# A change to a kernel

A Trainium2 kernel in raw Bass. Each change is traced through the code before it is run; then its result is given, and at the end why.

## The kernel

This version passes the check below. Parts that the changes do not touch are left out, as marked.

~~~python
import math
from contextlib import ExitStack
import numpy as np
import concourse.bass as bass
from concourse import mybir
F32 = mybir.dt.float32
F32R = mybir.dt.float32r
U8 = mybir.dt.uint8
I32 = mybir.dt.int32
ALU = mybir.AluOpType
ACT = mybir.ActivationFunctionType
AX = mybir.AxisListType
P = 128
B, S, C = 4, 512, 512
CV = 256
TOK = B * S
NT = TOK // P
TT = S // P
# ... lines 19 to 24 left out
EARLY_KEYS = GROUPS // 2
# ... lines 26 to 62 left out
def ln_stat_buffers(sb, sem):
# ... lines 64 to 67 left out
    R.rstd = sb("ln_rstd", [P, NT], F32)
# ... lines 69 to 84 left out
def ln_gpsimd(pool, R, shift=None):
# ... lines 86 to 88 left out
    def rstd(b):
        t = slice(TT * b, TT * b + TT)
        pool.wait_ge(R.stats_done, TT * (b + 1))
        ch.link(pool.tensor_scalar(R.veps[:, t], R.mv[:, t, 1], EPS, None, ALU.add))
        last = pool.tensor_tensor(R.rstd[:, t], R.veps[:, t], R.mhalf[:], ALU.pow)
        if shift is not None:
            ch.link(last)
            ch.link(pool.tensor_tensor(shift[:, t], R.mv[:, t, 0], R.rstd[:, t], ALU.mult))
            last = pool.tensor_scalar(shift[:, t], shift[:, t], -1.0, None, ALU.mult)
        last.then_inc(R.rstd_ready, 1)
        R.pool_links = ch.n
    return rstd
def ln_vector(dve, R, x, dst, bank, stored=None):
# ... lines 102 to 106 left out
    def norm(t):
# ... lines 108 to 115 left out
        dve.tensor_scalar(xn[:], x[:, t, :], R.mv[:, t, 0:1], R.rstd[:, t:t + 1], ALU.subtract,
# ... lines 117 to 135 left out
def program(nc, io):
# ... lines 137 to 143 left out
    with ExitStack() as top:
        G = Bag()
        sb, _, sem = scope(nc, top, "moe")
        G.moe_ln = ln_stat_buffers(sb, sem)
        sb, _, _ = scope(nc, top, "route")
        G.slot_token = sb("slot_token", [P, TABLE], I32)
        G.pos = [sb(f"slot{k}", [P, NT], I32) for k in range(2)]
        G.weight = [sb(f"weight{k}", [P, NT], F32) for k in range(2)]
        G.tile_expert = sb("tile_expert", [P, TILES], I32)
        G.sig = sb("shared_gate", [P, NT], F32)
        G.any_key = sb("any_key", [P, B], F32)
        x = top.enter_context(nc.sbuf_tensor("x", [P, NT, C], F32, align_bytes=ROW))
        ident = top.enter_context(nc.sbuf_tensor("ident", [P, P], F32, align_bytes=ROW))
        G.x, G.ident, G.ident_t = x, ident[:], ident
        G.had_dram, G.fold_dram = had_dram, fold_dram
        G.xn_dram, G.y_dram, G.k_dram, G.v_dram = xn_dram, y_dram, k_dram, v_dram
        with ExitStack() as moe:
# ... lines 161 to 170 left out
            G.ctx_ready = sem("ctx_ready")
# ... lines 172 to 199 left out
    G.x0h, G.x0l = (sb(f"xT_first_{n}", [P, KC, S], F32R) for n in ("hi", "lo"))
    G.w01h, G.w01l = (sb(f"w_first_{n}", [P, 2 * WSLICE], F32R) for n in ("hi", "lo"))
    ln_buffers(sb, sem, [G.rows[:, i * C:(i + 1) * C] for i in range(2 * SUBS)], G.moe_ln, (None, None))
    G.w_hi, G.w_ready = sem("w_hi"), sem("w_ready")
    G.raw_loaded = [sem(f"raw_loaded{j}") for j in range(GROUP)]
    G.xn_stored = [sem(f"xn_stored{i}") for i in range(2 * SUBS)]
# ... lines 206 to 228 left out
def channel_attention(nc, io, G):
# ... lines 230 to 232 left out
    STAGES, PER = 4, EARLY_KEYS
    KEYS_AFTER_SCORES = {-1: (0,), 0: (1,), 1: (2,), 2: (4,), 3: (7,), 4: (10,), 6: (11,), 7: (13,), 8: (15,)}
    KEYS_AT_END = {1: (3,), 2: (5, 6), 3: (8, 9), 6: (12,), 7: (14,)}
    KEYS = B * PER
# ... lines 237 to 240 left out
    with ExitStack() as ctx:
# ... lines 242 to 252 left out
        stages = G.weights[:, 2 * KV * S:2 * KV * S + STAGES * S].rearrange("p (k n) -> p k n", k=STAGES)
        wkr = stages[:, 0:KV, :]
        wkh, wkl = (sb(f"wk_{n}", [P, KV, PER * D], F32R) for n in ("hi", "lo"))
# ... lines 256 to 261 left out
        had = sb("h128", [P, P], F32)
# ... lines 263 to 281 left out
        key_stored = [sem(f"key_stored{i}") for i in range(STAGES)]
        M = Bag()
        M.wk_loaded = sem("wk_loaded")
        M.zeros_ready = sem("zeros_ready")
        M.wk_hi = sem("wk_hi")
        M.wk_ready = sem("wk_ready")
        M.key_done = sem("key_done")
        M.key_out = sem("key_out")
        M.ident_loaded = sem("ident_loaded")
        M.small_loaded = sem("small_loaded")
        M.const_loaded = sem("const_loaded")
        M.w_hi = sem("w_hi")
        M.w_ready = sem("w_ready")
        M.ctx_hi = sem("ctx_hi")
        M.ctx_ready = sem("ctx_ready")
        M.had_ready = sem("had_ready")
        M.qk_done = sem("qk_done")
        M.qk_hi = sem("qk_hi")
        M.qk_ready = sem("qk_ready")
        M.s_done = sem("s_done")
        M.max_ready = sem("max_ready")
        M.exp_done = sem("exp_done")
        M.norm_ready = sem("norm_ready")
        M.a_turned = sem("a_turned")
        M.a_hi = sem("a_hi")
        M.a_ready = sem("a_ready")
        M.x_done = sem("x_done")
        M.x_added = sem("x_added")
        M.chain = sem("chain")
        M.wd_scaled = sem("wd_scaled")
        M.wd_hi = sem("wd_hi")
        M.wd_ready = sem("wd_ready")
        M.wd_done = sem("wd_done")
        M.wd_out = sem("wd_out")
        G.used_sems = range(first_sem.num, M.wd_out.num + 1)
        G.last_sum = psA
# ... lines 318 to 329 left out
        with nc.Block() as block:
            @block.sync
            def _(sp):
                def load_ctx(b):
                    if b >= 2:
                        sp.wait_ge(M.ctx_ready, b - 1)
# ... lines 336 to 340 left out
                for b in range(B):
                    sp.dma_start(x[:, TT * b:TT * b + TT, :],
                                 io["x"][b].rearrange("(t p) c -> p t c", p=P)).then_inc(x_loaded[b], 16)
                    if b == 0:
                        at = KC * HPG * D
                        for k in range(KV):
                            sp.dma_start(wkr[:, k, :].rearrange("p (g d) -> p g d", g=PER),
                                         io["xa_w"][0:PER, :, at + k * D:at + (k + 1) * D].rearrange("g p d -> p g d")
                                         ).then_inc(M.wk_loaded, 16)
                        sp.dma_start(had[:], io["h128"]).then_inc(M.const_loaded, 16)
                        sp.dma_start(wdp[:], io["wscale_dp"].partition_broadcast(P)).then_inc(M.const_loaded, 16)
# ... lines 352 to 354 left out
                def store_key(u):
                    b, g = divmod(u, PER)
                    sp.wait_ge(M.key_out, u + 1)
                    sp.dma_start(G.k_dram[g * B + b], stages[:, u % STAGES, :]).then_inc(key_stored[u % STAGES], 16)
# ... lines 359 to 362 left out
                for n in range(NF):
# ... lines 364 to 366 left out
                    if n in SHARED_STEPS:
                        sp.wait_ge(M.ctx_ready, B)
                        if n != SHARED_STEPS[0]:
                            for i in range(STAGES):
                                sp.wait_ge(key_stored[i], 16 * (KEYS // STAGES))
                        j = SHARED_STEPS.index(n)
# ... lines 373 to 382 left out
            def _(pool):
                rstd = ln_gpsimd(pool, R)
                def ctx_low(b):
                    pool.wait_ge(M.ctx_hi, b + 1)
                    pool.wait_ge(M.ctx_ready, b)
                    pool.tensor_tensor(ctxl[b][:], ctxr[b % 2][:], f32(ctxh[b][:]),
                                       ALU.subtract).then_inc(M.ctx_ready, 1)
# ... lines 390 to 400 left out
                rstd(0)
                ctx_low(1)
                for i in range(NF + WD_LAG):
# ... lines 404 to 407 left out
                    if i == 0:
                        pool.wait_ge(M.const_loaded, 32)
                    if i < NF:
                        scale_wd(i)
                    if tt == 1 and b + 1 < B:
                        rstd(b + 1)
                    if i in CTX_STEPS:
                        ctx_low(CTX_STEPS.index(i) + 2)
# ... lines 416 to 420 left out
            def _(act):
                high = ln_scalar(act, R, xT_slot, lambda t: psT)
                next_high = ln_scalar(act, G.moe_ln, first_xT(G), next_bank)
                def key_copy(u):
                    act.wait_ge(M.key_done, u + 1)
                    if u >= STAGES:
                        act.wait_ge(key_stored[u % STAGES], 16 * (u // STAGES))
                    elif u < KV:
                        act.wait_ge(M.wk_ready, 1)
                    act.activation(stages[:, u % STAGES, :], key_bank(u)[:], ACT.Copy).then_inc(M.key_out, 1)
# ... lines 431 to 471 left out
                for i in range(NF + WD_LAG):
# ... lines 473 to 498 left out
                    if i == 0:
                        act.wait_ge(M.const_loaded, 32)
                        act.activation(hadr[:], had[:], ACT.Copy).then_inc(M.had_ready, 1)
                    if n >= 1:
                        wd_out(n - 1)
                    if i in CTX_STEPS:
                        ctx_high(CTX_STEPS.index(i) + 2)
# ... lines 506 to 511 left out
            def _(dve):
# ... lines 513 to 547 left out
                dve.tensor_tensor(ctxl[0][:], ctxr[0][:], f32(ctxh[0][:]), ALU.subtract).then_inc(M.ctx_ready, 1)
# ... lines 549 to 595 left out
            def _(pe):
                turn_x = ln_tensor(pe, R, ident, lambda t: psT)
                next_turn = ln_tensor(pe, G.moe_ln, ident, next_bank)
                def qk(b):
                    pe.wait_ge(M.ctx_ready, b + 1)
# ... lines 601 to 608 left out
                def key(u, i):
                    b, g = divmod(u, PER)
                    pe.wait_ge(M.ctx_ready, b + 1)
# ... lines 612 to 696 left out
def shared_expert(nc, io, G):
# ... lines 698 to 702 left out
    with ExitStack() as ctx:
# ... lines 704 to 721 left out
        M = Bag()
        M.w_hi, M.w_ready, raw_loaded, xn_stored = G.w_hi, G.w_ready, G.raw_loaded, G.xn_stored
        M.fold_loaded = sem("fold_loaded")
        M.fold_stored = sem("fold_stored")
        M.gate_done = sem("gate_done")
        M.up_done = sem("up_done")
        M.silu_done = sem("silu_done")
        M.hidden_steps = sem("hidden_steps")
        M.hidden_ready = sem("hidden_ready")
        M.hidden_free = sem("hidden_free")
        M.y_added = sem("y_added")
        M.const_loaded = sem("const_loaded")
        M.stored = sem("stored")
        M.prep = sem("prep")
        M.prep_pool = sem("prep_pool")
        M.prep_pe = sem("prep_pe")
        M.prep_act = sem("prep_act")
# ... lines 739 to 783 left out
        M.routed = sem("routed")
        M.counted = sem("counted")
        M.route_chain = sem("route_chain")
        M.counts_ready = sem("counts_ready")
        M.hot_ready = sem("hot_ready")
        M.table_summed = sem("table_summed")
        M.table_taken = sem("table_taken")
        G.shared_sems = range(M.gate_done.num, M.table_taken.num + 1)
        WEIGHT_PARTS = ((NG - 1) * GC + LAST) * 3
        FIRST_STEPS, FIRST_TURN = (B * LAST - 3, B * LAST - 2), B * LAST - 2
        G.last_y = psY
        G.first = Bag()
        def flat(t):
            return t[:].rearrange("p k n -> p (k n)")
        G.first.w = [(whi[3][:, 0:HALF], wlo[3][:, 0:HALF]), (flat(G.x0h)[:, 0:HALF], flat(G.x0l)[:, 0:HALF])]
        G.first.x = [R.xTl[:, k, 0:KC * SLOTS].rearrange("p (k n) -> p k n", k=KC) for k in (1, 2)]
# ... lines 800 to 822 left out
        with nc.Block() as block:
            @block.sync
            def _(sp):
                sp.dma_start(gr[:], io["router"]).then_inc(M.const_loaded, 16)
                sp.dma_start(consts[:], io["route_consts"].partition_broadcast(P)).then_inc(M.const_loaded, 16)
                sp.dma_start(sums[:], io["sums"]).then_inc(M.const_loaded, 16)
# ... lines 829 to 843 left out
            def _(pool):
                rstd = ln_gpsimd(pool, R, None)
                pool.iota(counts[:, 0:P], pattern=[[1, P]], base=0, channel_multiplier=0).then_inc(M.counts_ready, 1)
                pool.iota(counts[:, P:], pattern=[[P, NT]], base=0, channel_multiplier=1).then_inc(M.counts_ready, 1)
                for b in range(1, B):
                    rstd(b)
# ... lines 850 to 871 left out
            def _(act):
# ... lines 873 to 878 left out
                act.wait_ge(M.const_loaded, 48)
# ... lines 880 to 893 left out
                def body(g, gc, which):
                    for s in range(B * gc):
# ... lines 896 to 913 left out
                        if which == "last" and s in FIRST_STEPS:
                            first_high(FIRST_STEPS.index(s))
# ... lines 916 to 927 left out
            def _(dve):
# ... lines 929 to 1086 left out
                def body(g, gc, which):
# ... lines 1088 to 1096 left out
                    for s in range(B * gc):
# ... lines 1098 to 1123 left out
                        if which == "last":
                            tabulate(s)
                            if s in FIRST_STEPS:
                                first_low(FIRST_STEPS.index(s))
# ... lines 1128 to 1143 left out
            def _(pe):
# ... lines 1145 to 1220 left out
                def body(g, gc, which):
                    for s in range(B * gc):
                        if which == "middle" and s == COUNT_STEP + 1:
                            pe.wait_ge(M.routed, 3)
                        if which == "last" and s - 1 in FILL_STEPS:
                            pe.wait_ge(M.table_taken, FILL_STEPS.index(s - 1) + 1)
# ... lines 1227 to 1232 left out
                        if which == "last" and s in FILL_STEPS:
                            fill_table(FILL_STEPS.index(s), g * STEPS + s)
# ... lines 1235 to 1241 left out
    def __init__(self, j, it=0):
        r, q = divmod(j, 3)
        opening = isinstance(it, int) and it == 0 and j < 3
        self.j, self.it = j, it
# ... lines 1246 to 1263 left out
def load_expert(sp, io, G, t, raw, gate_loaded=None):
# ... lines 1265 to 1279 left out
def sparse_experts(nc, io, G):
    GATE, UP, DOWN = 0, KC * F_MOE, 2 * KC * F_MOE
    widths = [min(P, F_MOE - f * P) for f in range(FCH)]
    with ExitStack() as ctx:
# ... lines 1284 to 1301 left out
        M = Bag()
        gu_loaded, down_loaded, rows_loaded = G.gate_up_loaded, G.down_loaded, G.rows_loaded
        y_stored = G.y_stored
        M.mask_loaded = sem("mask_loaded")
        M.second_gate_loaded = sem("second_gate_loaded")
        M.tail_added = sem("tail_added")
        M.gu_hi = sem("gate_up_hi")
        M.gu_ready = sem("gate_up_ready")
        M.down_hi = sem("down_hi")
        M.down_ready = sem("down_ready")
        M.turned = sem("turned")
        M.x_hi = sem("x_hi")
        M.x_ready = sem("x_ready")
        M.h_done = sem("h_done")
        M.silu_done = sem("silu_done")
        M.prod_done = sem("prod_done")
        M.hT_done = sem("hidden_turned")
        M.hidden_hi = sem("hidden_hi")
        M.hidden_ready = sem("hidden_ready")
        M.y_done = sem("y_done")
        M.y_copied = sem("y_copied")
# ... lines 1323 to 1336 left out
        def at_least(eng, s, v):
            if not isinstance(v, int) or v > 0:
                eng.wait_ge(s, v)
        LAST = LAST_TILE
        G.raw_wkv = raw[1 - LAST.p]
        late_hidden = xh[1 - LAST.p][:].rearrange("p k n -> p (k n)")
        last_hh, last_hl = (late_hidden[:, i * FCH * P:(i + 1) * FCH * P].rearrange("p (f n) -> p f n", f=FCH)
                            for i in range(2))
        def small_hidden(t):
            return (last_hh, last_hl) if isinstance(t.n, int) and t.n == LAST.n else (hh[:, :, 0:P], hl[:, :, 0:P])
        ALL_SUBS = LAST.subs_before + LAST.subs
        G.last_row, G.last_bank = ysb[0], psY[0]
        with nc.Block() as block:
            @block.sync
            def _(sp):
                load_expert(sp, io, G, FIRST_TILE.after(1), raw[1], M.second_gate_loaded)
                sp.dma_start(mask8[:], io["mask"].partition_broadcast(P)).then_inc(M.mask_loaded, 16)
                sp.sem_clear(G.used_sems)
                def store_y(t):
                    for u in range(t.subs):
                        sp.wait_ge(M.y_copied, t.subs_before + SUBS + u + 1)
                        sp.dma_start(G.y_dram[bass.ds((t.block + u) * P, P), :], ysb[u][:]).then_inc(y_stored[u], 16)
                def body(t, which):
                    if not isinstance(t.n, int) or t.n + 2 < TILES:
                        sp.wait_ge(M.down_ready, t.n + 1)
                        load_expert(sp, io, G, t.after(2), raw[t.p])
                    elif t.n + 2 == TILES:
                        sp.wait_ge(M.turned, t.subs_before + t.subs)
                        load_context(sp, io, G, 0, 0)
                        sp.wait_ge(M.gu_ready, 2 * (t.n + 1))
                        sp.wait_ge(M.down_ready, t.n + 1)
                        load_wkv(sp, io, G)
# ... lines 1369 to 1374 stand in the diff
            @block.gpsimd
            def _(pool):
                for j in range(3, TILES + 1):
                    pool.wait_ge(M.turned, Tile(j - 1).subs_before)
                    gather_rows(pool, G, Tile(j))
                context_low(pool, G, 0)
            @block.scalar
            def _(act):
                def split_gate_up(t, halves=(0, 1)):
                    for a, b in [((GATE, UP), (UP, DOWN))[n] for n in halves]:
                        if a == GATE and second(t):
                            act.wait_ge(M.second_gate_loaded, 16)
                        else:
                            act.wait_ge(gu_loaded[t.p], (t.n + 2 - t.p) * 8)
                        act.activation(whi[t.p][:, a:b], raw[t.p][:, a:b], ACT.Copy).then_inc(M.gu_hi, 1)
                def split_down(t):
                    act.wait_ge(down_loaded[t.p], (t.n + 2 - t.p) * 8)
                    act.activation(whi[t.p][:, DOWN:], raw[t.p][:, DOWN:], ACT.Copy).then_inc(M.down_hi, 1)
                def turned_high(t):
                    for u in range(t.subs):
                        act.wait_ge(M.turned, t.subs_before + u + 1)
                        act.activation(xh[t.p][:, :, turned_columns(u)], psT[u][:].rearrange("p (k n) -> p k n", k=KC),
                                       ACT.Copy).then_inc(M.x_hi, 1)
                def copy_y(t, subs=None):
                    for u in subs or range(t.subs):
                        act.wait_ge(M.y_done, t.subs_before + u + 1)
                        at_least(act, y_stored[u], 16 * (t.bigs if u else t.n))
                        act.activation(ysb[u][:], psY[u][:], ACT.Copy).then_inc(M.y_copied, 1)
                def hidden_high(t):
                    act.wait_ge(M.hT_done, t.smalls + 1)
                    if t.j != LAST.j:
                        act.wait_ge(M.y_done, t.subs_before)
# ... lines 1407 to 1451 left out
            def _(dve):
                def split_gate_up(t, halves=(0, 1)):
                    for n in halves:
                        a, b = ((GATE, UP), (UP, DOWN))[n]
                        dve.wait_ge(M.gu_hi, t.n * 2 + n + 1)
                        dve.tensor_tensor(wlo[t.p][:, a:b], raw[t.p][:, a:b], f32(whi[t.p][:, a:b]), ALU.subtract).then_inc(M.gu_ready, 1)
# ... lines 1458 to 1470 left out
                dve.sem_inc(M.gu_ready, 2)
# ... lines 1472 to 1519 left out
            def _(pe):
# ... lines 1521 to 1572 left out
                def body(t, which):
                    pe.wait_ge(M.gu_ready, t.n * 2 + 2)
# ... lines 1575 to 1603 left out
def load_q(sp, io, G, g):
    n = KC * HPG * D
    sp.dma_start(G.weights[:, 0:n], io["xa_w"][g, :, 0:n]).then_inc(G.q_loaded, 16)
# ... lines 1607 to 1609 left out
def load_context(sp, io, G, b, i):
    sp.dma_start(context_buffer(G, i), io["ctxT"][b]).then_inc(G.ctx_loaded[i], 16)
# ... lines 1612 to 1615 left out
def context_low(pool, G, b):
    raw = context_buffer(G, b % 2).rearrange("p k n -> p (k n)")
    pool.wait_ge(G.ctx_hi, b + 1)
    pool.tensor_tensor(G.kvl[b % 2][:], raw, f32(G.kvh[b % 2][:]), ALU.subtract).then_inc(G.ctx_ready, 1)
def cross_attention(nc, io, G, L):
# ... lines 1621 to 1624 left out
    LAG = 8
    with ExitStack() as ctx:
# ... lines 1627 to 1630 left out
        LATE_KEYS = GROUPS - EARLY_KEYS
# ... lines 1632 to 1637 left out
        STAGES = len(stage)
# ... lines 1639 to 1658 left out
        L.first_gate, L.last_sums = psP[1], psO
# ... lines 1660 to 1666 left out
        M = Bag()
        kv_loaded = [sem(f"kv_loaded{i}") for i in range(2)]
        kv_stored = [sem(f"kv_stored{i}") for i in range(STAGES)]
        M.y_taken = sem("y_taken")
        M.row_copied = sem("row_copied")
        M.y_chain = sem("y_chain")
        M.o_loaded = sem("o_loaded")
        M.wkv_ready = sem("wkv_ready")
        M.kv_done = sem("kv_done")
        M.kv_out = sem("kv_out")
        M.kv_hi = sem("kv_hi")
        M.kv_ready = sem("kv_ready")
        M.q_hi = sem("q_hi")
        M.q_ready = sem("q_ready")
        M.wo_hi = sem("wo_hi")
        M.wo_ready = sem("wo_ready")
        M.proj_done = sem("proj_done")
        M.proj_hi = sem("proj_hi")
        M.proj_ready = sem("proj_ready")
        M.s_done = sem("s_done")
        M.max_ready = sem("max_ready")
        M.exp_done = sem("exp_done")
        M.inv_ready = sem("inv_ready")
        M.norm_even = sem("norm_even")
        M.norm_odd = sem("norm_odd")
        M.p_turned = sem("p_turned")
        M.pt_hi = sem("pt_hi")
        M.pt_ready = sem("pt_ready")
        M.o_done = sem("o_done")
        M.x_added = sem("x_added")
        M.chain = sem("chain")
        def ln_bank(t):
            return (psT + psO)[t % 4]
        def out_buf(b, h):
            return 2 if h == 1 else b % 2
        PER = 2 * TT + LATE_KEYS
        KVS = B * PER
# ... lines 1704 to 1709 stand in the diff
        def kv_unit(n):
            b, m = divmod(n, PER)
            if m < TT:
                return b, "v", (m, 0)
            if m < TT + LATE_KEYS:
                return b, "k", EARLY_KEYS + m - TT
            return b, "v", (m - TT - LATE_KEYS, 1)
        def kv_bank(n):
            if n >= AFTER_Q:
                return psP[n % 2]
            return psS[n % 2] if n >= BEFORE_Q - 4 else (psS + psP)[n % 4]
        def turned_after(n):
            return TURNS_AT.index(n) if n in TURNS_AT else None
        def turn_before(n):
            return max(turned_after(m) for m in range(n) if turned_after(m) is not None)
        def stored(eng, n):
            eng.wait_ge(kv_stored[n % STAGES], 16 * (n // STAGES + 1))
        FIRST_Q, SECOND_Q = Place(0, 1), Place(1, 0)
        FINAL_PV = Place(1 + 4 * (LASTU // 2) + 2, 0)
        def last_pv(pair, h, end):
            n = 1 if end and h == 1 else 2 * h
            return Place(1 + 4 * pair + n, n % 2)
        def next_q(pair, h):
            return Place(1 + 4 * pair + 1 + 2 * h, 1)
        def at_least(eng, s, v):
            if not isinstance(v, int) or v > 0:
                eng.wait_ge(s, v)
        def head_rows(w, h):
            return w[:, h * C:(h + 1) * C]
        def of_head(w, h):
            return w.rearrange("p (k n) -> p k n", k=KC)[:, :, h * D:(h + 1) * D]
        def groups(eng, body):
            body(0, "first")
            with repeat(nc, eng, 1, GROUPS - 1) as g:
                body(g, "middle")
            body(GROUPS - 1, "last")
        def units(g, which):
            for ul in range(UNITS):
                left = UNITS - 1 - ul if which == "last" else UNITS
                yield ul, ul // HPG, ul % HPG, g * B + ul // HPG, g * UNITS + ul, g * TILES + TT * ul, left
        def halves(g, ul, tt):
            return g * (TILES // 2) + (TT * ul + tt) // 2
        with nc.Block() as block:
            @block.sync
            def _(sp):
# ... lines 1755 to 1766 stand in the diff
                    sp.dma_start(raw[:, S:].rearrange("p (t d) -> p t d", t=TT),
                                 G.v_dram[b, :, :, bass.ds(g * D, D)].rearrange("t p d -> p t d")).then_inc(done, 16)
                def load_o(g):
                    sp.wait_ge(M.q_ready, g * HPG + HPG)
                    sp.dma_start(ro, io["xa_w"][g, :, NQ + NKV:]).then_inc(M.o_loaded, 16)
                def next_kv(pair, g, b):
                    sp.wait_ge(M.kv_ready, pair + 1)
                    load_kv(pair + 2, g + (b + 2) // B, (b + 2) % B)
                for n in range(KVS):
                    b, kind, at = kv_unit(n)
# ... lines 1777 to 1782 stand in the diff
                        sp.wait_ge(G.ctx_ready, 3)
                        load_kv(0, 0, 0)
                for n in range(KVS - STAGES, KVS):
                    stored(sp, n)
                sp.wait_ge(G.ctx_ready, B)
# ... lines 1788 to 1793 stand in the diff
                load_down(sp, G, L, 0)
                next_kv(0, 0, 0)
                with repeat(nc, sp, 1, GROUPS) as g:
                    sp.wait_ge(M.wo_ready, g * HPG + 1)
                    load_q(sp, io, G, g)
                    for b in range(1, B):
                        next_kv((g - 1) * B + b, g - 1, b)
                    next_kv(g * B, g, 0)
                    load_o(g)
                next_kv((GROUPS - 1) * B + 1, GROUPS - 1, 1)
                sp.wait_ge(M.wo_ready, GROUPS * HPG + 1)
                load_gate_up(sp, io, G, L, 1)
            @block.gpsimd
            def _(pool):
                rstd = ln_gpsimd(pool, R, shift)
                def kv_low(pair, b):
                    pool.wait_ge(M.kv_hi, pair + 1)
                    pool.tensor_tensor(kvl[b % 2][:], rawkv[b % 2], f32(kvh[b % 2][:]), ALU.subtract).then_inc(M.kv_ready, 1)
                def gather_y(t):
                    if t >= RING:
                        pool.wait_ge(M.y_taken, t - RING + 1)
                    for k in range(2):
                        pool.indirect_dma_start(
                            out=y_rows[t % RING][k], out_offset=None, in_=G.y_dram,
                            in_offset=bass.IndirectOffsetOnAxis(ap=G.pos[k][:, t:t + 1], axis=0)).then_inc(y_loaded[t % RING], 16)
                context_low(pool, G, 1)
# ... lines 1820 to 1829 stand in the diff
                def body(g, which):
                    for b in range(B):
                        if not (which == "last" and b == B - 1):
                            if which == "last" and b == B - 2:
                                next_rstd(0)
                                pool.wait_ge(L.const_loaded, 48)
                                row_fly(pool, L, 0)
                            kv_low(g * B + b + 1, (b + 1) % B)
                next_rstd = ln_gpsimd(pool, L.R, L.shift)
                groups(pool, body)
                for t in range(1, TT):
                    row_fly(pool, L, t)
                next_rstd(1)
                for t in range(TT, TT + 2):
                    row_fly(pool, L, t)
            @block.scalar
            def _(act):
                def kv_high(loads, b):
                    act.wait_ge(kv_loaded[b % 2], 32 * loads)
                    act.activation(kvh[b % 2][:], rawkv[b % 2], ACT.Copy).then_inc(M.kv_hi, 1)
                def kv_copy(n):
                    b, kind, at = kv_unit(n)
                    act.wait_ge(M.kv_done, n + 1)
                    if n == 1:
                        act.wait_ge(M.wkv_ready, 1)
                    if n >= STAGES:
                        stored(act, n - STAGES)
                    scale = some[:, b:b + 1] if kind == "v" else 1.0
                    act.activation(stage[n % STAGES][:], kv_bank(n)[:], ACT.Copy, scale=scale).then_inc(M.kv_out, 1)
                def split_q(g, h):
                    act.wait_ge(G.q_loaded, 16 * (g + 1))
                    act.activation(of_head(wqh[:], h), of_head(rq, h), ACT.Copy).then_inc(M.q_hi, 1)
# ... lines 1862 to 1870 left out
                                   accum_out=tot[:, slot:slot + 1]).then_inc(M.exp_done, 1)
                def normalise(n, slot):
                    act.wait_ge(M.inv_ready, n + 1)
                    act.activation(prob[slot][:], prob[slot][:], ACT.Copy, scale=inv[:, slot:slot + 1]).then_inc(M.norm_odd, 1)
                def turned_high(i, tt):
                    act.wait_ge(M.p_turned, i + 1)
                    act.activation(PTh[:, :, tt * P:(tt + 1) * P], psT[tt % 2][:].rearrange("p (k n) -> p k n", k=TT),
                                   ACT.Copy).then_inc(M.pt_hi, 1)
                act.wait_ge(G.y_stored[0], 16 * LAST_TILE.n)
                act.activation(G.last_row[:], G.last_bank[:], ACT.Copy).then_inc(M.row_copied, 1)
                act.activation(idle[:, 0:1], ident[:, 0:1], ACT.Exp)
                act.wait_ge(G.wk_loaded, 16 * KV)
                act.activation(wkh, rw[:, 0:NK], ACT.Copy).then_inc(G.wkv_hi, 1)
                high = ln_scalar(act, R, xT_tile(R), ln_bank)
                def norm(t):
                    if t % TT == 0:
                        act.wait_ge(R.rstd_ready, t // TT + 1)
                    if t >= 2:
                        act.wait_ge(R.xn_turned, t - 1)
                    act.activation(R.xn[t % 2][:], x[:, t, :], ACT.Identity, bias=shift[:, t:t + 1],
                                   scale=R.rstd[:, t:t + 1]).then_inc(R.xn_ready, 1)
                for n in range(KVS):
                    kv_copy(n)
                    if n == FIRST_TURN - 1:
                        norm(0)
                        norm(1)
                    if n % PER == PER - 1 and n // PER + 2 < B:
                        act.wait_ge(M.kv_done, n + 1)
                        context_high(act, G, n // PER + 2)
                    t = turned_after(n)
                    if t is not None:
# ... lines 1902 to 1908 stand in the diff
                        kv_high(1, 0)
                    if n == BEFORE_Q - 1:
                        act.wait_ge(M.y_taken, NT)
                        proj_high(FIRST_Q, qh[0])
                        proj_high(SECOND_Q, qh[1])
                    if n == AFTER_Q:
                        exp(0, 0)
                        exp(1, 1)
                        normalise(0, 1)
                    if n == AFTER_Q + 2:
                        exp(2, 2)
                def body(g, which):
                    for ul, b, h, pair, u, i, left in units(g, which):
                        has_pv = not (which == "first" and ul == 0)
                        def beside(at):
                            if which != "last":
                                return
                            if at == (4, 0):
                                act.wait_ge(L.const_loaded, 48)
                                act.activation(L.hadr[:], L.had[:], ACT.Copy).then_inc(L.had_ready, 1)
                                row_norm(act, G, L, 0)
                            if at == (4, 1):
                                row_norm(act, G, L, 1)
                            if at == (5, 1):
                                u_high(act, L, 0, psO[1])
                                row_norm(act, G, L, 2)
                            if at == (5, 3):
                                u_high(act, L, 1, psO[0])
                            if at == (6, 0):
                                row_norm(act, G, L, 3)
                            if at == (6, 1):
# ... lines 1940 to 1994 left out
                        if ul == UNITS - 3 and which != "last":
                            act.wait_ge(M.proj_done, next_q(pair, 0).n + 1)
                            split_q(g + 1, 0)
                        if ul == UNITS - 2 and which != "last":
                            act.wait_ge(M.proj_done, next_q(pair - 1, 1).n + 1)
                            split_q(g + 1, 1)
# ... lines 2001 to 2008 left out
            def _(dve):
                def split_q(g, h):
                    dve.wait_ge(M.q_hi, g * HPG + h + 1)
                    dve.tensor_tensor(of_head(wql[:], h), of_head(rq, h), f32(of_head(wqh[:], h)),
                                      ALU.subtract).then_inc(M.q_ready, 1)
# ... lines 2014 to 2027 left out
                def invert(i, slot):
                    dve.wait_ge(M.exp_done, i + 1)
                    return dve.reciprocal(inv[:, slot:slot + 1], tot[:, slot:slot + 1])
                def normalise(i, slot, n):
                    invert(i, slot).then_inc(M.chain, 1)
                    dve.wait_ge(M.chain, n + 1)
                    dve.tensor_scalar(prob[slot][:], prob[slot][:], inv[:, slot:slot + 1], None,
                                      ALU.mult).then_inc(M.norm_even, 1)
                def turned_low(i, tt):
                    dve.wait_ge(M.pt_hi, i + 1)
                    dve.tensor_tensor(PTl[:, :, tt * P:(tt + 1) * P], psT[tt % 2][:].rearrange("p (k n) -> p k n", k=TT),
                                      f32(PTh[:, :, tt * P:(tt + 1) * P]), ALU.subtract).then_inc(M.pt_ready, 1)
                def add_x(pair, b, tt):
                    dve.wait_ge(M.o_done, pair * TT + tt + 1)
                    t = TT * b + tt
                    dve.tensor_tensor(x[:, t, :], psO[tt % 2][:], x[:, t, :], ALU.add).then_inc(M.x_added, 1)
                yc = Chain(dve, M.y_chain)
                def add_experts(t):
                    dve.wait_ge(y_loaded[t % RING], 32 * (t // RING + 1))
                    for k in range(2):
                        yc.link(dve.scalar_tensor_tensor(out=x[:, t, :], in0=y_rows[t % RING][k], scalar=G.weight[k][:, t:t + 1],
                                                         in1=x[:, t, :], op0=ALU.mult, op1=ALU.add))
                    dve.sem_inc(M.y_taken, 1)
                dve.sem_inc(M.wo_ready, 1)
                dve.wait_ge(G.wkv_hi, 2)
                dve.tensor_tensor(wvl[1], value_half(raw_values(G), 1), f32(value_half(wvh, 1)),
                                  ALU.subtract).then_inc(M.wkv_ready, 1)
                dve.wait_ge(G.wkv_hi, 3)
                dve.tensor_tensor(wkl, rw[:, 0:NK], f32(wkh), ALU.subtract).then_inc(M.wkv_ready, 1)
                stats, norm, low = ln_vector(dve, R, x, xT_tile(R), ln_bank)
                def first_softmax():
                    masked_max(0, 0, 0)
# ... lines 2060 to 2074 stand in the diff
                        proj_low(FIRST_Q, qh[0], ql[0])
                        proj_low(SECOND_Q, qh[1], ql[1])
                    if i >= LAG and turn_before(AFTER_Q + 1) == i - LAG:
                        first_softmax()
                    if i >= LAG and turn_before(AFTER_Q + 3) == i - LAG:
                        masked_max(2, 2, 0)
                    if i == NT + LAG - 2:
                        normalise(2, 2, halves(0, 0, 2))
                    if i >= LAG and BY_VECTOR <= i - LAG + 3 < NT:
                        dve.wait_ge(R.xn_ready, i - LAG + 3)
                        norm(i - LAG + 3)
                def body(g, which):
                    for ul, b, h, pair, u, i, left in units(g, which):
                        nb = (ul + 1) // HPG % B
                        has_pv = not (which == "first" and ul == 0)
                        has_output = not (which == "first" and ul < HPG)
                        ob = (b - 1) % B
                        def beside(at):
                            if which != "last":
                                return
                            if at in STAT_PLACES:
                                for t in STAT_PLACES[at]:
                                    dve.wait_ge(M.x_added, (g * B + t // TT) * TT + t % TT + 1)
                                    next_stats(t)
                            if at == (5, 1):
                                u_low(dve, L, 0, psO[1])
                            if at == (5, 3):
                                u_low(dve, L, 1, psO[0])
                            if at == (6, 1):
                                rot_low(dve, L, 0, 0, psO[1])
                            if at == (6, 2):
                                rot_low(dve, L, 0, 1, psP[1])
# ... lines 2107 to 2152 left out
                        if ul == UNITS - 3 and which != "last":
                            split_q(g + 1, 0)
                        if ul == UNITS - 2 and which != "last":
                            split_q(g + 1, 1)
# ... lines 2157 to 2166 left out
            def _(pe):
# ... lines 2168 to 2179 left out
                def key_value(n):
                    b, kind, at = kv_unit(n)
                    if n % PER == 0:
                        pe.wait_ge(G.ctx_ready, b + 1)
# ... lines 2184 to 2334 left out
                pe.wait_ge(L.gu_ready, 1)
# ... lines 2336 to 2370 left out
def final_events(steps):
# ... lines 2372 to 2375 left out
    for s, st in enumerate(steps):
# ... lines 2377 to 2387 left out
        st.event = st.first + members.index(own)
        for r, ev in zip(st.tail, [ev for ev in members if ev is not own]):
            steps[r].read = st.first + members.index(ev)
# ... lines 2391 to 2404 left out
def final_buffers(nc, ctx, G):
    sb, _, sem = scope(nc, ctx, "late")
    L = Bag()
    L.xTh = sb("xT_hi", [P, KC, TOK], F32R)
    L.unsplit_a = same_place(nc, "late_unsplit_a", [P, KC, TOK])
    L.xTl = sb("xT_lo", [P, KC, TOK], F32R)
    L.unsplit_b = same_place(nc, "late_unsplit_b", [P, KC, TOK])
    L.wqh, L.wql = sb("wq_hi", [P, 2 * C], F32R), sb("wq_lo", [P, 2 * C], F32R)
    L.rows = sb("rows", [P, 4 * C], F32)
    L.row = [L.rows[:, i * C:(i + 1) * C] for i in range(4)]
    L.had, L.hadr = sb("h128", [P, P], F32), sb("h128_r", [P, P], F32R)
    L.tabs = sb("tables", [P, 3, NF], F32)
    L.scales = sb("scales", [P, 2, NF], F32)
    L.shift = sb("ln_shift", [P, NT], F32)
    L.R = ln_stat_buffers(sb, sem)
    L.gu_hi = [L.wqh, G.kvh[0]]
    L.gu_lo = [L.wql, G.kvl[0]]
    L.places = {6: G.rows[:, 0:S], 7: G.rows[:, S:2 * S]}
    L.normed = sem("normed")
    L.signed = sem("signed")
# ... lines 2425 to 2432 left out
    L.const_loaded = sem("const_loaded")
# ... lines 2434 to 2437 left out
    L.gu_ready = sem("gate_up_ready")
# ... lines 2439 to 2449 left out
def split_gate_up_lo(dve, G, L, s):
    dve.wait_ge(L.gu_hi_done, splits_before(s) + 1)
    dve.tensor_tensor(L.gu_lo[s % 2][:], final_raw(G, s)[0], f32(L.gu_hi[s % 2][:]), ALU.subtract).then_inc(L.gu_ready, 1)
def row_norm(act, G, L, t):
# ... lines 2454 to 2456 left out
    act.activation(row_place(L, t), G.x[:, t, :], ACT.Identity, bias=L.shift[:, t:t + 1],
                   scale=L.R.rstd[:, t:t + 1]).then_inc(L.normed, 1)
# ... lines 2459 to 2542 left out
def final_ffn(nc, io, G, L):
    with ExitStack() as ctx:
# ... lines 2545 to 2604 left out
        def x_count(p, name):
            return p * len(X_ORDER[0]) + X_ORDER[p].index(name) + 1
        PRODUCTS = "p1", "p2", "p5", "p6", "p7", "p3"
        SUMS = "gate_a", "p1_p6", "p1_p6_p5", "p1_p6_p7", "up_b", "gate_b", "up_a"
        def product_count(q, name):
            return q * len(PRODUCTS) + PRODUCTS.index(name) + 1
        def added_count(q, name):
            return q * len(SUMS) + SUMS.index(name) + 1
# ... lines 2613 to 2618 left out
        with nc.Block() as block:
            @block.sync
            def _(sp):
# ... lines 2622 to 2633 left out
                for s, st in enumerate(STEPS):
                    if s + 3 < NSTEPS:
                        sp.wait_ge(L.gu_ready, splits_before(s + 1))
# ... lines 2637 to 2646 left out
            def _(pool):
                rstd = ln_gpsimd(pool, L.R, L.shift)
# ... lines 2649 to 2651 left out
                def weight_sums(s):
                    pool.wait_ge(L.gu_ready, splits_before(s) + 1)
# ... lines 2654 to 2658 left out
                for s in range(NSTEPS):
                    if is_pair(s + 1):
                        weight_sums(s + 1)
                    if s in RSTD:
                        rstd(RSTD[s])
# ... lines 2664 to 2818 left out
            def _(dve):
# ... lines 2820 to 2827 left out
                def split_sums(s):
                    if is_pair(s):
                        dve.wait_ge(L.gu_hi_done, splits_before(s) + 2)
                        dve.tensor_tensor(sum_lo[s % 2][:], final_raw(G, s)[0], f32(sum_hi[s % 2][:]),
                                          ALU.subtract).then_inc(L.gu_ready, 1)
# ... lines 2833 to 2931 left out
                ch.link(dve.tensor_tensor(up_s, L.tabs[:, 0, :], L.tabs[:, 2, :], ALU.mult))
                dve.tensor_scalar(gate_s, L.tabs[:, 1, :], float(C ** -0.5), None, ALU.mult).then_inc(M.scaled, 1)
# ... lines 2934 to 3036 left out
            def _(pe):
# ... lines 3038 to 3042 left out
                def gate_up(s):
# ... lines 3044 to 3048 left out
                    pe.wait_ge(L.gu_ready, splits_before(s) + 1)
# ... lines 3050 to 3070 left out
                def pair_up(s, between):
# ... lines 3072 to 3075 left out
                    pe.wait_ge(L.gu_ready, splits_before(s) + 1)
# ... lines 3077 to 3089 left out
                    pe.wait_ge(L.gu_ready, splits_before(s) + 2)
# ... lines 3091 to 3168 left out
def kernel(**inputs):
# ... lines 3170 to 3191 left out
    arrays = {
# ... lines 3193 to 3196 left out
        "h128": h,
# ... lines 3198 to 3212 left out
        "ffn_tables": np.stack([wsc[0].T, wsc[1].T, a["L1_ffn_SU_dp"].reshape(NF, P).T], axis=1),
# ... lines 3214 to 3221 left out
~~~

## The check

Each version is built for the chip and then run in the instruction-level simulator with its race detector on. The run must end, and the outputs must be finite and agree with the reference within bounds. A version can fail by a data race, a semaphore race, a deadlock, NaN or inf, wrong values, a read of memory that it has not written, or a refusal by the build. The simulator fills memory that was never written with NaN and refuses most reads of bytes that still belong to an earlier tile. The race detector takes semaphore waits and drains, with what follows from them, as order. Queue order serves between TensorE's matmuls and transposes, except in the row-tile case below; on another engine it does not order a compute instruction's write after an earlier compute instruction's read, whatever the distance. It also counts as data races, when nothing orders them, two engines on one PSUM bank and 32-partition quadrant, reads included; two matmuls from different row tiles of one tiling mode into one bank and quadrant; and two Pool instructions in which different Q7 cores both read or both write the same 16 partitions, the cores being counted from each operand's start partition. A wait on an engine's compute instruction covers its earlier compute instructions. Most reads of SBUF or PSUM bytes last written under another tensor's name are refused, padding included.

## Change 1, to the kernel above

~~~diff
--- before.py
+++ after.py
@@ -1369,6 +1369,8 @@
                     else:
                         sp.wait_ge(M.turned, ALL_SUBS)
                         load_context(sp, io, G, 1, 1)
+                        sp.wait_ge(M.gu_ready, 2 * (t.n + 1))
+                        load_q(sp, io, G, 0)
                     if which != "first":
                         store_y(t.after(-1))
                 steps(sp, body)
@@ -1704,6 +1706,8 @@
         BEFORE_Q = KVS - 10
         AFTER_Q = BEFORE_Q + 2
         FIRST_TURN = PER + 8
+        LAST_CTX = PER - 2
+        ROOTS_AT = (2 * TT - 1, 3 * TT - 1, NT - 2)
         BY_VECTOR = NT - TT
         TURNS_AT = [FIRST_TURN + 2 * t for t in range(NT - 6)] + [AFTER_Q - 1, AFTER_Q, AFTER_Q + 2, AFTER_Q + 3,
                                                                   KVS - 3, KVS - 2]
@@ -1755,12 +1759,8 @@
                 sp.wait_ge(M.row_copied, 1)
                 sp.dma_start(G.y_dram[LAST_TILE.block * P:(LAST_TILE.block + 1) * P, :],
                              G.last_row[:]).then_inc(G.y_stored[0], 16)
-                for b in range(2, B):
-                    sp.wait_ge(G.ctx_ready, b - 1)
-                    load_context(sp, io, G, b, b % 2)
-                load_q(sp, io, G, 0)
-                sp.dma_start(L.had[:], io["h128"]).then_inc(L.const_loaded, 16)
-                sp.dma_start(L.tabs[:], io["ffn_tables"]).then_inc(L.const_loaded, 16)
+                sp.wait_ge(G.ctx_ready, 1)
+                load_context(sp, io, G, 2, 0)
                 def load_kv(pair, g, b):
                     raw, done = rawkv[b % 2], kv_loaded[b % 2]
                     sp.dma_start(raw[:, 0:S], G.k_dram[bass.ds(pair, 1), :, :].rearrange("one p s -> p (one s)")).then_inc(done, 16)
@@ -1777,6 +1777,9 @@
                     to = G.k_dram[at * B + b] if kind == "k" else G.v_dram[b, at[0], :, at[1] * S:(at[1] + 1) * S]
                     sp.wait_ge(M.kv_out, n + 1)
                     sp.dma_start(to, stage[n % STAGES][:]).then_inc(kv_stored[n % STAGES], 16)
+                    if n == LAST_CTX:
+                        sp.wait_ge(G.ctx_ready, 2)
+                        load_context(sp, io, G, B - 1, 1)
                     if n == BEFORE_Q - 8:
                         for first in range(TT):
                             stored(sp, first)
@@ -1788,6 +1791,8 @@
                 sp.sem_clear(G.shared_sems)
                 load_kv(1, 0, 1)
                 load_o(0)
+                sp.dma_start(L.had[:], io["h128"]).then_inc(L.const_loaded, 16)
+                sp.dma_start(L.tabs[:], io["ffn_tables"]).then_inc(L.const_loaded, 16)
                 sp.wait_ge(R.xn_turned, NT)
                 sp.dma_start(L.row[3], io["su_ug"].partition_broadcast(P)).then_inc(L.const_loaded, 16)
                 load_gate_up(sp, io, G, L, 0)
@@ -1820,10 +1825,8 @@
                 for u in range(SUBS):
                     pool.wait_ge(G.y_stored[u], 16 * (BIGS if u else BIGS + SMALLS))
                 for t in range(NT):
-                    if t in (2 * TT - 1, NT - 1):
-                        rstd(t // TT - 1)
-                    if t == 3 * TT:
-                        rstd(1)
+                    if t in ROOTS_AT:
+                        rstd(ROOTS_AT.index(t))
                     gather_y(t)
                 rstd(B - 1)
                 kv_low(0, 0)
@@ -1902,7 +1905,7 @@
                         high(t)
                         if t + 2 < BY_VECTOR:
                             norm(t + 2)
-                    if n == PER + 4:
+                    if n == STAGES - 1:
                         split_q(0, 0)
                         split_q(0, 1)
                     if n == BEFORE_Q - 2:
@@ -2060,15 +2063,14 @@
                     masked_max(1, 1, 0)
                     normalise(0, 0, 0)
                     invert(1, 1).then_inc(M.inv_ready, 1)
+                split_q(0, 0)
+                split_q(0, 1)
                 for i in range(NT + LAG):
                     if i < NT:
                         add_experts(i)
                         stats(i)
-                    if i in (TT + 1, 3 * TT):
+                    if i in (TT + 1, 3 * TT - 1):
                         context_low(dve, G, 2 if i == TT + 1 else 3)
-                    if i == LAG - 2:
-                        split_q(0, 0)
-                        split_q(0, 1)
                     if i >= LAG:
                         low(i - LAG)
                     if i >= LAG and turn_before(BEFORE_Q) == i - LAG:
~~~

### Trace

1. The hunks in order.
- Sparse experts, SP, last body: adds a wait on `M.gu_ready` and `load_q(sp, io, G, 0)` (writes `G.weights[:, 0:n]`, increments `G.q_loaded`).
- Constants: `LAST_CTX`, `ROOTS_AT`.
- Cross attention, SP start: the loop over contexts 2 and 3, the `load_q` and the `had`/`tabs` loads go; a wait for `G.ctx_ready` 1 and the load of context 2 into buffer 0 stay.
- SP store loop: context 3 is loaded into buffer 1 at `n == LAST_CTX`.
- SP after `load_o(0)`: the `had` and `tabs` loads.
- Pool: places of `rstd(0..2)`.
- Act: `split_q` moves from n = PER + 4 to n = STAGES - 1.
- DVE: `split_q` moves before the loop; `context_low(dve, G, 3)` moves from i = 3*TT to 3*TT - 1.

2. Numbers. TT = 4, NT = 16, B = 4. The early-key lists name keys 0 to 15, so EARLY_KEYS = 4, GROUPS = 8, LATE_KEYS = 4. Then PER = 12, KVS = 48, BEFORE_Q = 38, AFTER_Q = 40, FIRST_TURN = 20. TURNS_AT is 20, 22, ..., 38, then 39, 40, 42, 43, 45, 46. LAST_CTX = 10, ROOTS_AT = (7, 11, 14). STAGES is not printed.

3. Does the early `load_q` overwrite expert weights still being read? The last tile has t.n = TILES - 1, so the wait is 2*TILES. DVE begins with `dve.sem_inc(M.gu_ready, 2)` and adds 2 per further tile, each after `dve.wait_ge(M.gu_hi, t.n * 2 + n + 1)`. Reaching 2*TILES therefore puts both Act's and DVE's reads of gate and up in every raw buffer behind the DMA. The down part starts at 2*KC*F_MOE. Here n = KC*HPG*D matches the 2*C = 1024 columns of `L.wqh`, so it stays in gate and up if F_MOE is at least 128; FCH chunks of up to P columns suggest this, though F_MOE is not printed.

4. Does `load_q` meet the wkv bytes, in `raw[1 - LAST.p]`? In the old order `load_q` followed only `row_copied` and `ctx_ready` 2, neither of which follows Act's read `act.activation(wkh, rw[:, 0:NK], ...)`, since Act does the row copy earlier. An overlap would already have raced there, so the regions are disjoint. If the q bytes lie in the unused rest of that buffer, SP's earlier waits on `gu_ready` and `down_ready` for TILES - 2 cover them.

5. Can the new SP wait stall the sparse block? `store_y(t.after(-1))`, for tile TILES - 2, now comes after it. The copy of the last tile's row, into `G.last_row`, waits for that store, but it stands in the next block. The last split must therefore precede that copy on Act. `copy_y` of TILES - 2 needs stores only through TILES - 3, issued a body earlier. No cycle.

6. Is `G.q_loaded` lost to a clear? `sp.sem_clear(G.used_sems)` stands at the head of this SP program, before the increment. The later clear covers `gate_done` to `table_taken`, the shared expert's own names. The definition of `q_loaded` is left out; it is absent from cross attention's printed list and lives on `G` beside `ctx_loaded`, which the sparse block already uses. Act's first wait is 16; later groups add 16 each as before.

7. Contexts. Context 2 keeps its wait of 1. Context 3 waits for `ctx_ready` 2, supplied by Pool's `context_low(pool, G, 1)`, which itself waited for Act's `ctx_hi` 2; both readers of buffer 1 are done. DVE's third increment cannot fill in for it: DVE reaches i = 5 only after gathers that Pool issues after `context_low(1)`. SP is at n = 10 after `kv_out` 11, while Act wants context 3 at n = 23, so the load is issued in time. SP's wait at n = 30 for `ctx_ready` 3 needs only context 2.

8. Does DVE's front `split_q` deadlock? It waits for `q_hi` 1 and 2, from Act at n = STAGES - 1. Act reaches that after `kv_copy(0..STAGES-1)`; no stage is reused yet, and its only printed DVE need is `wkv_ready` 1, which DVE raises before `split_q`. The key weights' second `wkv_ready` is raised there too. The q load was issued in the preceding block, so SP's store loop is not needed. The wait closes. Part of PE's `key_value` is left out.

9. Could the early writes to `wqh`/`wql` meet bytes still in flight, such as `G.last_row`'s store? Act's old split at n = 16 had no gather behind it, so `wqh` was not protected by `y_stored`. `wql` formerly followed add_experts 0 to 6, hence Pool's `y_stored` waits; that order has now gone. No printed line shows `wql` overlapping bytes still in flight. Nothing else in the removed hunk guarded it.

10. Roots. At t = 7 `rstd(0)` needs stats 4. At t = 11 `rstd(1)` needs stats 8, with gathers 0 to 10 issued; at t = 14 `rstd(2)` needs stats 12, with gathers 0 to 13 issued. DVE at i = 11 must have done low(2), which needs Act's high(2) at n = 24; that comes before norm(4), which needs `rstd(1)`. norm(8) follows high(6) at n = 32, and `rstd(2)` needs only i = 11. No loop, and the order 0, 1, 2, 3 keeps the `rstd_ready` counts.

11. `context_low(dve, G, 3)` at i = 11 waits for `ctx_hi` 4, from Act at n = 23. At i = 10 low(2) already needed Act at n = 24, so this adds no blocking. Its `kvl[1]` write follows `kv_done` 24, the end of the b = 1 units; PE needs `ctx_ready` 4 at n = 36.

12. `had` and `tabs` move after `load_o(0)`, before the `su_ug` load. Act and Pool readers wait for `const_loaded` 48, which all three loads must complete to give. The Trainium skill says a full DMA count means landed data and an intermediate one does not; 48 is the full total.

13. Weighing. No printed line yields a failure. The riskiest access is the q load into `G.weights` during the last expert tile, closed by `sp.wait_ge(M.gu_ready, 2 * (t.n + 1))`. The remaining doubts are unseen aliases of `wql` and the layout of `G.weights`. The forecast is that the version passes.

Verdict before the run: it passes the check (chance of passing: 76 in 100).

### Result

The version failed with a semaphore race.

~~~text
SemaphoreRace: DVE (I-10301) increments semaphore 116:route_ctx_ready from 2 to 3 and is not ordered after PE (I-11840)'s wait for it >= 2, which can be met by Pool (I-8878) (incremented it to 2) and also by this update: on hardware the wait may pass after either.
~~~

## Trying a fix

DVE's increment from 2 to 3 is `context_low(dve, G, 2)` at i = 5; PE's wait for 2 is `key_value(12)`; Pool's increment to 2 is `context_low(pool, G, 1)`. DVE follows `ctx_hi` 3, hence Act at n = 11 and `kv_done` 12, all before PE's wait. Gathers 0 to 5 follow Pool's subtract only in issue: their `y_loaded` does not show that it completed. Before the change SP waited for `ctx_ready` 2 ahead of every store, and Act's stage reuse likely carried that order to DVE. Moving this wait to `n == LAST_CTX` removed it. The repair can order DVE's increment after Pool's; a DVE wait for 2 does so directly and leaves SP's later load of context 3. Increment 4 follows 3 on DVE, so it is covered too.

~~~diff
--- before.py
+++ after.py
@@ -2071,4 +2071,5 @@
                         stats(i)
                     if i in (TT + 1, 3 * TT - 1):
+                        dve.wait_ge(G.ctx_ready, 2)
                         context_low(dve, G, 2 if i == TT + 1 else 3)
                     if i >= LAG:
~~~

The third increment now follows both Pool increments, so the waits for 2 on PE and SP are safe although neither precedes it. No cycle arises: Pool issues `context_low(1)` before gathers that DVE has already awaited. At i = 11 the count is already 3. What remains is a hidden second fault, likely an alias of `wql`, now written early, or another order that SP's early wait supplied. The patch itself adds no buffer and changes no count. Chance of passing: 83 in 100.

The patched version passed the check.

The run confirms that `dve.wait_ge(G.ctx_ready, 2)` removes the reported race and uncovers no second one; the patched version was not run on a chip. It cures the fault: DVE's third increment follows Pool's second. What it gives up is DVE's freedom to pass an unfinished Pool subtract. The wait is also met at i = 11, where it adds nothing. A wait for 2 on SP before its store loop would restore the old order only if `STAGES` is at most 11. "all before PE's wait" is too strong: `kv_done` 12 is merely not ordered after it. The role of stage reuse rests on `STAGES`, left out.

## Why change 1 failed

The rule, from the message and the settled behaviour of counters: an increment that a wait did not count is safe when ordered after that wait, or after the increments that the wait counted. It races when ordered after neither and the wait can be met by it in place of one that the wait counted.

Before the change, SP's wait ahead of its first store, carried on by Act's `stored(act, n - STAGES)`, gave the second kind of order, if `STAGES` is at most 11.

On a chip, DVE adding first would let PE read an unfinished `kvl[1]`. Whether Pool could lag that far is unclear (not run).

The trace in hindsight. Step 7 went wrong: "DVE's third increment cannot fill in for it: DVE reaches i = 5 only after gathers that Pool issues after `context_low(1)`." It took issue order on Pool for completion. The Trainium skill says Pool's completion gates only what waits on that instruction's semaphore and does not hold back the next Pool instruction. `rstd(0)`, whose links likely wait on Pool's compute, comes at t = 7, too late for DVE at i = 5.

Step 7 also checked only SP's wait, never PE's for b = 1. Following the moved wait from the store of n = 10 to Act's `stored(act, n - STAGES)` at n = 11 would have shown the loss: that copy needs store 11 - STAGES, which for any `STAGES` of at least 1 SP issues before the wait's new place.

No step names this second service of the moved SP wait, and step 13 names the wrong riskiest place. The patched version keeps the early `load_q`, the early `split_q` and the moved roots, and passes.

To carry over. When a wait on a counter raised by several engines moves later in a queue, list every later instruction it ordered through stores and other semaphores, and check that each next increment still follows the previous engine's, or else follows the waits that it could meet. A DMA's completion semaphore does not show that an earlier compute instruction on the issuing Pool queue has finished, unless Pool waited for it or drained before issuing the DMA.
